# A change to a kernel

A Trainium2 kernel in Tile. Each change is traced through the code before it is run; then its result is given, and at the end why.

## The inputs

From the reference program:

~~~python
kernel_name = 'mk_sandwich_d1_jaxref_r8_e9f66d'
~~~

The reference program's inputs, by name, type and shape:

~~~text
L0_attn_x: float32 [1, 2048, 256]
L0_attn_wq_codes: float32 [256, 2048]
L0_attn_wq_scales: float32 [8, 2048]
L0_attn_bq: float32 [2048]
L0_attn_wk_codes: float32 [256, 2048]
L0_attn_wk_scales: float32 [8, 2048]
L0_attn_bk: float32 [2048]
L0_attn_wv_codes: float32 [256, 2048]
L0_attn_wv_scales: float32 [8, 2048]
L0_attn_bv: float32 [2048]
L0_attn_wo_codes: float32 [2048, 256]
L0_attn_wo_scales: float32 [64, 256]
L0_attn_bo: float32 [256]
L0_ffn_Wr: float32 [256, 8]
L0_ffn_Wg: float32 [8, 256, 176]
L0_ffn_Wu: float32 [8, 256, 176]
L0_ffn_Wd: float32 [8, 176, 256]
~~~

## The kernel

This version passes the check below.

~~~python
from contextlib import ExitStack
import concourse.bass as bass
import concourse.tile as tile
from concourse import bass_isa, mybir
from concourse.masks import make_identity
from concourse._compat import with_exitstack
F32 = mybir.dt.float32
F32R = mybir.dt.float32r
BF = mybir.dt.bfloat16
HP = mybir.dt.float16
I32 = mybir.dt.int32
U32 = mybir.dt.uint32
AF = mybir.ActivationFunctionType
ALU = mybir.AluOpType
AX = mybir.AxisListType
PSUM = bass.MemoryType.PSUM
DRAM = bass.MemoryType.DRAM
S = 2048
D = 256
NH = 16
F = NH * 128
NT = S // 128
E = 8
I = 176
EI = E * I
NCH = EI // 128
EPS = 1e-5
ISQ = 1.0 / 128.0 ** 0.5
XS = 1024.0
PS = 16384.0
POOL_COLS = 512
@with_exitstack
def sandwich(
    ctx: ExitStack,
    tc: tile.TileContext,
    x: bass.AP,
    wq_codes: bass.AP,
    wq_scales: bass.AP,
    bq: bass.AP,
    wk_codes: bass.AP,
    wk_scales: bass.AP,
    bk: bass.AP,
    wv_codes: bass.AP,
    wv_scales: bass.AP,
    bv: bass.AP,
    wo_codes: bass.AP,
    wo_scales: bass.AP,
    bo: bass.AP,
    wr: bass.AP,
    wg: bass.AP,
    wu: bass.AP,
    wd: bass.AP,
    sel: bass.AP,
    sel8: bass.AP,
    out: bass.AP,
):
    nc = tc.nc
    const = ctx.enter_context(tc.tile_pool(name="const", bufs=1))
    dram = ctx.enter_context(tc.tile_pool(name="dram", bufs=1, space=DRAM))
    ot_d = [dram.tile([128, NH, 2, 512], HP, name=f"ot_d{b}") for b in range(4)]
    nhalf = const.tile([128, 4], F32)
    nc.gpsimd.memset(nhalf, -0.5)
    bqT = const.tile([128, NH], F32)
    bkT = const.tile([128, NH], F32)
    sig = const.tile([128, 4], F32)
    def rstd_of(mv, n, pool):
        v = pool.tile([128, n], F32, name="ln_v")
        nc.vector.tensor_scalar(v, mv[:, :, 1], EPS, None, ALU.add)
        r = pool.tile([128, n], F32, name="ln_r")
        nc.gpsimd.tensor_tensor(r, v, nhalf[:, :n], ALU.pow)
        return r
    manual = ctx.enter_context(tc.manual_schedule())
    ident = const.tile([128, 128], F32)
    ident_h = const.tile([128, 128], HP)
    iota8 = const.tile([128, 8], F32)
    one3 = const.tile([3, 128], F32)
    bvT = const.tile([128, NH], F32)
    bv3 = const.tile([128, NH, 3], BF)
    crow = const.tile([128, D], F32)
    rst = const.tile([128, 2, E], F32)
    rw = const.tile([128, 2, 2, E], F32R)
    res = const.tile([128, 2, NH], F32)
    def tail_consts(i):
        if i == 0:
            nc.sync.dma_start(out=bvT, in_=bv.rearrange("(h p) -> p h", p=128))
            nc.sync.dma_start(out=crow, in_=bo.partition_broadcast(128))
            nc.sync.dma_start(out=rst, in_=wr.rearrange("(kc p) e -> p kc e", p=128))
            make_identity(nc, ident)
            nc.gpsimd.iota(iota8, [[1, 8]], base=0, channel_multiplier=0,
                           allow_small_or_imprecise_dtypes=True)
            nc.gpsimd.memset(one3, 1.0)
        else:
            nc.gpsimd.tensor_copy(ident_h, ident)
            nc.gpsimd.tensor_copy(bv3[:, :, 0], bvT)
            nc.gpsimd.tensor_tensor(res[:, 0], bvT, bv3[:, :, 0], ALU.subtract)
            nc.gpsimd.tensor_copy(bv3[:, :, 1], res[:, 0])
            nc.gpsimd.tensor_tensor(res[:, 1], res[:, 0], bv3[:, :, 1], ALU.subtract)
            nc.gpsimd.tensor_copy(bv3[:, :, 2], res[:, 1])
            nc.gpsimd.tensor_copy(rw[:, 0], rst)
            nc.gpsimd.tensor_tensor(rw[:, 1], rst, rw[:, 0].bitcast(F32), ALU.subtract)
    small = ctx.enter_context(tc.tile_pool(name="small", bufs=4))
    proj_ctx = ExitStack()
    xpool = proj_ctx.enter_context(tc.tile_pool(name="xT", bufs=1, side="right"))
    xnT = xpool.tile([128, NT, 4, 128], HP)
    wpool = proj_ctx.enter_context(tc.tile_pool(name="w", bufs=2, side="right"))
    stage = proj_ctx.enter_context(tc.tile_pool(name="stage", bufs=1, side="right"))
    W = {}
    raw = {}
    def load_w(p, which, pool, eng, sbufs=1):
        codes, scales = {
            "q": (wq_codes, wq_scales),
            "k": (wk_codes, wk_scales),
            "v": (wv_codes, wv_scales),
        }[which]
        cols = bass.ts(p, 256)
        sc = pool.tile([128, 2, 256], F32, name="st_s", bufs=sbufs)
        sv = scales.rearrange("(kc b) n -> b kc n", b=4)
        for b in range(4):
            eng.dma_start(
                out=sc[32 * b : 32 * b + 32],
                in_=sv[b : b + 1, :, cols].to_broadcast([32, 2, 256]),
            )
        cd = pool.tile([128, 2, 256], F32, name="st_c", bufs=sbufs)
        eng.dma_start(
            out=cd, in_=codes.rearrange("(kc p) n -> p kc n", p=128)[:, :, cols]
        )
        raw[(p, which)] = (sc, cd)
    def scale_s(which):
        f = sig[:, 1:2] if which == "v" else 1.0 / XS
        ps, sc, cd = raw[(0, which)]
        nc.scalar.activation(sc, ps, AF.Copy, scale=f)
        raw[(0, which)] = (sc, cd)
    def dequant(p, which):
        sc, cd = raw.pop((p, which))
        f = sig[:, 1:2] if which == "v" else 1.0 / XS
        if p > 0:
            nc.gpsimd.tensor_scalar(sc, sc, f, 1.0, ALU.mult, ALU.mult)
        w = wpool.tile([128, 2, 256], BF, name="w" + which)
        nc.gpsimd.tensor_tensor(w, cd, sc, ALU.mult)
        W[(p, which)] = w
    psS = ctx.enter_context(tc.tile_pool(name="psS", bufs=3, space=PSUM))
    psA = ctx.enter_context(tc.tile_pool(name="psA", bufs=1, space=PSUM))
    kqv = ctx.enter_context(tc.tile_pool(name="kqv", bufs=2))
    soft_ctx, pt_ctx = ExitStack(), ExitStack()
    K = {}
    Q = {}
    V = {}
    pending = []
    def flush():
        while pending:
            pending.pop(0)()
    def proj_psum(tag):
        if tag == "s":
            return psS.tile([128, 2, 512], F32, name="pjs", tag="s", bufs=3)[:, 0]
        return psA.tile([128, 512], F32, name="pj", tag=tag)
    def proj_qk(which, h, b, tag="pj"):
        w = W[(h // 2, which)]
        bias = (bqT if which == "q" else bkT)[:, h : h + 1]
        ps = proj_psum(tag)
        col = bass.ts(h % 2, 128)
        n = 0
        for kc in range(2):
            for hl in range(2):
                nc.tensor.matmul(
                    ps, w[:, kc, col], xnT[:, 4 * b : 4 * b + 4, hl * 2 + kc, :],
                    start=(n == 0), stop=(n == 3),
                )
                n += 1
        t = kqv.tile([128, 2, 512], F32R, name=which + "T", bufs=8 if which == "k" else 2)
        nc.scalar.activation(t[:, 0, :], ps, AF.Identity, bias=bias)
        pending.append(lambda: nc.vector.scalar_tensor_tensor(
            t[:, 1, :], ps, bias, t[:, 0, :].bitcast(F32), ALU.add, ALU.subtract
        ))
        (Q if which == "q" else K)[(h, b)] = t
    def proj_v(p, t0, n, tag="pj"):
        w = W[(p, "v")]
        ps = proj_psum(tag)
        for j in range(n):
            i = 0
            for kc in range(2):
                for hl in range(2):
                    nc.tensor.matmul(
                        ps[:, bass.ts(j, 256)], xnT[:, t0 + j, hl * 2 + kc, :],
                        w[:, kc, :], start=(i == 0), stop=(i == 3),
                    )
                    i += 1
        if t0 % 4 == 0:
            V[(p, t0 // 4)] = kqv.tile([128, 2, 4, 256], HP, name="v", bufs=7)
        v = V[(p, t0 // 4)]
        sl = slice(t0 % 4, t0 % 4 + n)
        psv = ps[:, : n * 256].rearrange("p (t d) -> p t d", d=256)
        nc.scalar.copy(v[:, 0, sl, :], psv)
        pending.append(lambda: nc.vector.tensor_tensor(
            v[:, 1, sl, :], psv, v[:, 0, sl, :], ALU.subtract
        ))
    with tc.tile_pool(name="start", bufs=4) as st:
        xv = x.rearrange("b (c t p) d -> p (b c) t d", p=128, t=4)
        xts = [st.tile([128, 4, D], F32, name="xt") for c in range(4)]
        s8 = st.tile([8, 2, 128], F32, bufs=1)
        smax = st.tile([128, 128], F32, bufs=1)
        sc8 = st.tile([8, 3, 256], F32, bufs=1)
        nc.sync.dma_start(out=xts[0], in_=xv[:, 0])
        nc.scalar.dma_start(
            out=smax, in_=wv_scales.rearrange("b (c n) -> (b c) n", n=128)
        )
        nc.sync.dma_start(out=xts[1], in_=xv[:, 1])
        nc.scalar.dma_start(out=s8, in_=sel8)
        nc.sync.dma_start(out=xts[2], in_=xv[:, 2])
        cds = {}
        for i, (which, codes, scales) in enumerate(
            (("k", wk_codes, wk_scales), ("q", wq_codes, wq_scales), ("v", wv_codes, wv_scales))
        ):
            nc.scalar.dma_start(out=sc8[:, i], in_=scales[:, 0:256])
            cd = st.tile([128, 2, 256], F32, name="cd0", bufs=3)
            nc.sync.dma_start(
                out=cd, in_=codes.rearrange("(kc p) n -> p kc n", p=128)[:, :, 0:256]
            )
            cds[which] = (i, cd)
            if which == "k":
                nc.sync.dma_start(out=xts[3], in_=xv[:, 3])
        nc.sync.dma_start(out=bkT, in_=bk.rearrange("(h p) -> p h", p=128))
        nc.sync.dma_start(out=bqT, in_=bq.rearrange("(h p) -> p h", p=128))
        for which, (i, cd) in cds.items():
            ps = psS.tile([128, 2, 512], F32, name="scb", tag="s", bufs=3)
            for kc in range(2):
                nc.tensor.matmul(
                    ps[:, 0, bass.ts(kc, 256)], s8[:, kc], sc8[:, i], start=True, stop=True
                )
            sc = st.tile([128, 2, 256], F32, name="sc0", bufs=3)
            raw[(0, which)] = (ps[:, 0].rearrange("p (k n) -> p k n", k=2), sc, cd)
        sm = st.tile([128, 4], F32, bufs=1)
        nc.vector.tensor_reduce(sm[:, 0:1], smax, AX.X, ALU.max)
        nc.vector.tensor_scalar(sm[:, 1:2], sm[:, 0:1], 1e-30, None, ALU.max)
        nc.gpsimd.partition_all_reduce(
            sm[:, 2:3], sm[:, 1:2], 128, bass_isa.ReduceOp.max
        )
        mvs, rs, xns, xhls = {}, {}, {}, {}
        def ln0_stats(c):
            mvs[c] = st.tile([128, 4, 2], F32, name="mv")
            bs = st.tile([128, 4, 6], F32, name="bs")
            for t in range(4):
                nc.vector.bn_stats(bs[:, t], xts[c][:, t, :])
            for t in range(4):
                nc.vector.bn_aggr(mvs[c][:, t, :], bs[:, t])
            rs[c] = rstd_of(mvs[c], 4, st)
        def ln0_norm(c):
            r2 = st.tile([128, 4], F32, name="r2")
            nc.vector.tensor_scalar(r2, rs[c], XS, None, ALU.mult)
            xn = st.tile([128, 4, D], F32, name="xn", bufs=4)
            for t in range(4):
                nc.vector.tensor_scalar(
                    xn[:, t, :], xts[c][:, t, :], mvs[c][:, t, 0:1], r2[:, t : t + 1],
                    ALU.subtract, ALU.mult,
                )
            xhl = st.tile([128, 4, 2, D], HP, name="xhl", bufs=4)
            nc.scalar.copy(xhl[:, :, 0, :], xn)
            xns[c], xhls[c] = xn, xhl
        def ln0_low(c, eng):
            eng.tensor_tensor(
                xhls[c][:, :, 1, :], xns[c], xhls[c][:, :, 0, :], ALU.subtract
            )
            nc.sync.dma_start_transpose(
                out=xnT[:, 4 * c : 4 * c + 4].rearrange("p t j q -> p (t j) q"),
                in_=xhls[c].rearrange("p t l d -> p (t l d)"),
            )
        ln0_stats(0)
        ln0_stats(1)
        nc.vector.tensor_scalar(
            sm.bitcast(I32)[:, 3:4], sm.bitcast(I32)[:, 2:3], 0x7F800000, None,
            ALU.bitwise_and,
        )
        nc.vector.tensor_scalar(sig[:, 2:3], sm[:, 3:4], 0.125, None, ALU.mult)
        nc.vector.reciprocal(sig[:, 0:1], sig[:, 2:3])
        nc.vector.tensor_scalar(sig[:, 1:2], sig[:, 0:1], 1.0 / XS, None, ALU.mult)
        scale_s("k")
        scale_s("q")
        dequant(0, "k")
        dequant(0, "q")
        ln0_norm(0)
        ln0_stats(2)
        ln0_norm(1)
        scale_s("v")
        ln0_low(0, nc.gpsimd)
        ln0_stats(3)
        dequant(0, "v")
        ln0_norm(2)
        ln0_low(1, nc.vector)
        ln0_norm(3)
        ln0_low(2, nc.vector)
        proj_qk("k", 0, 0, "s")
        ln0_low(3, nc.vector)
        proj_qk("q", 0, 0)
        flush()
        proj_qk("k", 0, 1, "s")
        flush()
        proj_v(0, 0, 2, "pv")
        proj_v(0, 2, 2)
        flush()
    pt = pt_ctx.enter_context(tc.tile_pool(name="pt", bufs=2, reuse_waits="tile"))
    soft = soft_ctx.enter_context(tc.tile_pool(name="soft", bufs=2, reuse_waits="tile"))
    PT = {}
    def scores_half(h, t, half, m):
        q = Q[(h, t // 4)]
        qc = bass.ts(t % 4, 128)
        s = psS.tile([128, 2, 512], F32, name="s")
        for j in range(2):
            k = K[(h, 2 * half + j)]
            nc.tensor.matmul(s[:, j, :], q[:, 0, qc], k[:, 0, :], start=True, stop=False)
            nc.tensor.matmul(s[:, j, :], q[:, 0, qc], k[:, 1, :], start=False, stop=False)
        for j in range(2):
            k = K[(h, 2 * half + j)]
            nc.tensor.matmul(s[:, j, :], q[:, 1, qc], k[:, 0, :], start=False, stop=True)
        nc.vector.tensor_reduce(
            m[:, half : half + 1], s.rearrange("p a b -> p (a b)"), AX.X, ALU.max
        )
        return s
    def negmax(m):
        nc.vector.tensor_scalar(
            m[:, 2:3], m[:, 0:1], m[:, 1:2], -ISQ, ALU.max, ALU.mult
        )
    def softmax(h, t, ss, m):
        p = soft.tile([128, S], F32, name="p")
        for half in range(2):
            nc.scalar.activation(
                p[:, bass.ts(half, 1024)], ss[half].rearrange("p a b -> p (a b)"),
                AF.Exp, bias=m[:, 2:3], scale=ISQ, accum_out=m[:, 3 + half : 4 + half],
            )
        return p
    def recip(m):
        nc.vector.tensor_scalar(
            m[:, 5:6], m[:, 3:4], m[:, 4:5], 1.0 / PS, ALU.add, ALU.mult
        )
        nc.vector.reciprocal(m[:, 6:7], m[:, 5:6])
    def high_part(h, t, m, p):
        ph = soft.tile([128, S], HP, name="ph", bufs=3)
        nc.scalar.activation(ph, p, AF.Copy, scale=m[:, 6:7])
        if t % 4 == 0:
            PT[(h, t // 4)] = pt.tile([128, 4, 32, 128], HP, name="pt")
        nc.sync.dma_start_transpose(
            out=PT[(h, t // 4)][:, t % 4, 0:16, :], in_=ph
        )
        return ph
    CV = S - POOL_COLS
    def low_part(h, t, m, p, ph):
        pl = soft.tile([128, S], HP, name="pl")
        nc.vector.scalar_tensor_tensor(
            pl[:, :CV], p[:, :CV], m[:, 6:7], ph[:, :CV], ALU.mult, ALU.subtract
        )
        if CV < S:
            pr = soft.tile([128, POOL_COLS], F32, name="pr", bufs=1)
            nc.gpsimd.tensor_scalar(pr, p[:, CV:], m[:, 6:7], 1.0, ALU.mult, ALU.mult)
            nc.gpsimd.tensor_tensor(pl[:, CV:], pr, ph[:, CV:], ALU.subtract)
        nc.sync.dma_start_transpose(
            out=PT[(h, t // 4)][:, t % 4, 16:32, :], in_=pl
        )
    pvps = {}
    def pv_part(h, b, c0, c1):
        d = PT[(h, b)]
        if c0 == 0:
            pvps[(h, b)] = psA.tile([128, 512], F32, name="pv")
        ps = pvps[(h, b)]
        dc = bass.ts(h % 2, 128)
        for c in range(c0, c1):
            v = V[(h // 2, c // 4)]
            vh, vl = v[:, 0, c % 4, dc], v[:, 1, c % 4, dc]
            nc.tensor.matmul(ps, vh, d[:, :, c, :], start=(c == 0), stop=False)
            nc.tensor.matmul(ps, vh, d[:, :, 16 + c, :], start=False, stop=False)
            nc.tensor.matmul(ps, vl, d[:, :, c, :], start=False, stop=(c == 15))
        if c1 == 16:
            if (h, b) == (NH - 1, 3):
                o = kqv.tile([128, 2, 512], HP, name="o_last", tag="v", bufs=7)
            else:
                o = soft.tile([128, 2, 512], HP, name="o", bufs=1)
            nc.scalar.activation(o[:, 0, :], ps, AF.Copy, scale=1.0 / PS)
            nc.vector.scalar_tensor_tensor(
                o[:, 1, :], ps, 1.0 / PS, o[:, 0, :], ALU.mult, ALU.subtract
            )
            nc.gpsimd.dma_start(out=ot_d[b][:, h], in_=o)
    QK = {0: ("q", 0, 1), 2: ("k", 1, 0), 4: ("q", 0, 2), 6: ("k", 1, 1),
          8: ("q", 0, 3), 10: ("k", 1, 2), 12: ("q", 1, 0), 14: ("k", 1, 3)}
    def fill(h, t):
        p = h // 2
        if h == 0 and t < 6:
            proj_v(0, 4 + 2 * t, 2, "pv")
        if t in QK:
            kind, dh, b = QK[t]
            if h + dh < NH:
                proj_qk(kind, h + dh, b)
        elif h % 2 == 0:
            if t in (3, 5) and h > 0:
                proj_v(p, 12 + (t - 3) // 2, 1)
            elif t == 7 and h > 0:
                proj_v(p, 14, 2)
            elif t >= 9 and p + 1 < NH // 2:
                proj_v(p + 1, (t - 9) // 2, 1)
        elif p + 1 < NH // 2:
            proj_v(p + 1, 4 + t // 2, 1)
    def pv_unit(u):
        n, e = divmod(u - PVLAG, 8)
        if 0 <= n < 4 * NH:
            pv_part(n // 4, n % 4, 2 * e, 2 * e + 2)
    wo = []
    so = wo_scales.rearrange("(h b) n -> b h n", b=4)
    co = wo_codes.rearrange("(h p) n -> p h n", p=128)
    wo_raw = {}
    def load_wo(j):
        hs = slice(4 * j, 4 * j + 4)
        sc = kqv.tile([128, 4, D], F32, name="wos", tag="kT", bufs=8)
        for b in range(4):
            nc.sync.dma_start(
                out=sc[32 * b : 32 * b + 32],
                in_=so[b : b + 1, hs].to_broadcast([32, 4, D]),
            )
        cd = kqv.tile([128, 4, D], F32, name="woc", tag="kT", bufs=8)
        nc.sync.dma_start(out=cd, in_=co[:, hs])
        wo_raw[j] = (sc, cd)
    def dequant_wo(j):
        sc, cd = wo_raw.pop(j)
        if j % 2 == 0:
            wo.append(kqv.tile([128, 8, D], BF, name="wo", tag="v", bufs=7))
        hs = slice(4 * (j % 2), 4 * (j % 2) + 4)
        nc.gpsimd.tensor_tensor(wo[j // 2][:, hs], cd, sc, ALU.mult)
    def bias_row():
        pb = psA.tile([128, 512], F32, name="pb", tag="pj")
        for h in range(NH):
            nc.tensor.matmul(
                pb[:3, :D], bv3[:, h, :], wo[h // 8][:, h % 8, :],
                start=(h == 0), stop=(h == NH - 1),
            )
        b3 = small.tile([3, D], F32, name="b3", bufs=1)
        nc.scalar.copy(b3, pb[:3, :D])
        return b3
    def bias_row2(b3):
        pb2 = psA.tile([128, 512], F32, name="pb2", tag="pj")
        nc.tensor.matmul(pb2[:, :D], one3, b3, start=True, stop=True)
        nc.vector.tensor_tensor(crow, pb2[:, :D], crow, ALU.add)
    def split_piece(dst, stg, on_pool):
        nc.scalar.copy(dst[0], stg)
        eng = nc.gpsimd if on_pool else nc.vector
        eng.tensor_tensor(dst[1], stg, dst[0].bitcast(F32), ALU.subtract)
    gu_raw = {}
    def load_gu(src, i, pool, tag, bufs, eng=None):
        kc, eh = divmod(i, 2)
        stg = pool.tile([128, 4, I], F32, name="gu_raw", tag=tag, bufs=bufs)
        (eng or nc.sync).dma_start(
            out=stg,
            in_=src.rearrange("e (kc p) i -> kc p e i", p=128)[kc][:, 4 * eh : 4 * eh + 4],
        )
        return stg
    def split_gu(dst, i, stg, on_pool):
        kc, eh = divmod(i, 2)
        cs = slice(4 * I * eh, 4 * I * eh + 4 * I)
        split_piece(
            (dst[:, 0, kc, cs], dst[:, 1, kc, cs]),
            stg.rearrange("p e i -> p (e i)"), on_pool,
        )
    OIN = {}
    def load_oi(b, half, j, tag="kT"):
        oi = kqv.tile(
            [128, 4, 2, 256], HP, name="oi", tag=tag, bufs={"kT": 8, "v": 7, "qT": 2}[tag]
        )
        nc.sync.dma_start(
            out=oi, in_=ot_d[b][:, 4 * j : 4 * j + 4, :, bass.ts(half, 256)]
        )
        OIN[(b, half, j)] = oi
    PVLAG = 13
    NS = NH * NT
    prev = None
    gw = selt = None
    gst = {}
    def late(t):
        nonlocal gw, selt
        if t < 4:
            load_wo(t)
        if 1 <= t < 5:
            dequant_wo(t - 1)
        if t == 10:
            bias_row2(gst.pop("b3"))
        if t == 9:
            gst["b3"] = bias_row()
            proj_ctx.close()
            rp = ctx.enter_context(tc.tile_pool(name="gw", bufs=1, side="right"))
            gw = rp.tile([128, 2, 2, EI], F32R)
            selt = rp.tile([16, EI], HP)
            nc.sync.dma_start(out=selt, in_=sel)
        if 10 <= t < 14:
            split_gu(gw, t - 10, gst.pop(t - 10), True)
        if 5 <= t < 9:
            gst[t - 5] = load_gu(wg, t - 5, kqv, "kT", 8)
        if t == 9:
            load_oi(0, 1, 0, "v")
        if 11 <= t < 15:
            load_oi(0, 0, t - 11)
        if t == 15:
            load_oi(0, 1, 1, "qT")
    X1 = {}
    XV = x.rearrange("b (c t p) d -> p (b c) t d", p=128, t=4)
    for g in range(NS + 2):
        h, t = divmod(g, NT)
        live = g < NS
        if live:
            if t in (0, 3, 6) and h % 2 == 0 and h + 2 < NH:
                load_w(h // 2 + 1, "vkq"[t // 3], stage, nc.sync)
            m = small.tile([128, 8], F32, name="m", bufs=6)
            s0 = scores_half(h, t, 0, m)
            if g == 0:
                proj_qk("k", 0, 2)
                proj_qk("k", 0, 3, "pv")
                flush()
        if g == NS:
            load_oi(0, 1, 2)
            load_oi(0, 1, 3)
            X1[0] = kqv.tile([128, 4, D], F32, name="x1_0", tag="kT", bufs=8)
            nc.sync.dma_start(out=X1[0], in_=XV[:, 0])
        if prev is not None:
            recip(prev[2])
        flush()
        pv_unit(2 * g)
        if prev is not None:
            hl = high_part(*prev)
        if live:
            s1 = scores_half(h, t, 1, m)
            negmax(m)
            p = softmax(h, t, (s0, s1), m)
        pv_unit(2 * g + 1)
        if prev is not None:
            low_part(*prev, hl)
        if live:
            fill(h, t)
            prev = (h, t, m, p)
        else:
            prev = None
        if h % 2 == 0 and t in (2, 5, 8) and h + 2 < NH:
            dequant(h // 2 + 1, "vkq"[t // 3])
        if h == 0 and t in (8, 9):
            tail_consts(t - 8)
        if h == NH - 1:
            late(t)
    UEND = 2 * (NS + 2)
    AT, MV, XT, CT = {}, {}, {}, {}
    OPS = {}
    def aux_psum(shape, dtype, name, tag):
        if tag == "s":
            return psS.tile(shape, dtype, name=name + "_s", tag="s", bufs=3)
        return psA.tile(shape, dtype, name=name, tag=tag)
    def op_mm(b, half, js, tag="pj"):
        if js[0] == 0:
            if half == 0:
                AT[b] = kqv.tile([128, 4, D], F32, name="at", tag="qT", bufs=2)
                MV[b] = small.tile([128, 4, 2], F32, name="mv")
            OPS[(b, half)] = aux_psum([128, 2, D], F32, "op", tag)
        ps = OPS[(b, half)]
        for j in js:
            oi = OIN.pop((b, half, j))
            for t in range(2):
                for hh in range(4):
                    for hl in range(2):
                        nc.tensor.matmul(
                            ps[:, t], oi[:, hh, hl, bass.ts(t, 128)],
                            wo[j // 2][:, 4 * (j % 2) + hh, :],
                            start=(j == 0 and t == 0 and hh == 0 and hl == 0),
                            stop=(j == 3 and t == 1 and hh == 3 and hl == 1),
                        )
        if js[-1] == 3:
            at = AT[b]
            tt = slice(2 * half, 2 * half + 2)
            nc.vector.scalar_tensor_tensor(
                at[:, tt], ps, sig[:, 2:3],
                crow.unsqueeze(1).to_broadcast([128, 2, D]), ALU.mult, ALU.add,
            )
            stats(at, MV[b], 2 * half, 2 * half + 2)
    def op_pass(b, half, tag="pj"):
        op_mm(b, half, (0, 1, 2, 3), tag)
    def stats(src, mv, t0, t1):
        bs = small.tile([128, 4, 6], F32, name="bs")
        for t in range(t0, t1):
            nc.vector.bn_stats(bs[:, t], src[:, t, :])
        for t in range(t0, t1):
            nc.vector.bn_aggr(mv[:, t, :], bs[:, t])
    def norm(dst, src, mv, r):
        for t in range(4):
            nc.vector.tensor_scalar(
                dst[:, t, :], src[:, t, :], mv[:, t, 0:1], r[:, t : t + 1],
                ALU.subtract, ALU.mult,
            )
    R1, R2, MV2 = {}, {}, {}
    def ln_a(b):
        R1[b] = rstd_of(MV[b], 4, small)
    def ln_b1(b):
        norm(AT[b], AT[b], MV[b], R1[b])
        nc.vector.tensor_tensor(X1[b], AT[b], X1[b], ALU.add)
    def ln_b2(b):
        MV2[b] = small.tile([128, 4, 2], F32, name="mv2")
        stats(X1[b], MV2[b], 0, 4)
        R2[b] = rstd_of(MV2[b], 4, small)
    def ln_c(b):
        norm(AT[b], X1[b], MV2[b], R2[b])
    def tr(b, kc, tag="pj"):
        xn = AT[b]
        if kc == 0:
            XT[b] = tl.tile([128, 2, 2, 512], F32R, name="xT", bufs=2)
        xT = XT[b]
        ps = aux_psum([128, 512], F32, "trp", tag)
        for t in range(4):
            nc.tensor.transpose(ps[:, bass.ts(t, 128)], xn[:, t, bass.ts(kc, 128)], ident)
        nc.scalar.copy(xT[:, 0, kc], ps)
        nc.vector.tensor_tensor(xT[:, 1, kc], ps, xT[:, 0, kc].bitcast(F32), ALU.subtract)
    LGT, LG, CHL = {}, {}, {}
    def router_a(b, tag="pj"):
        xT = XT[b]
        ps = aux_psum([8, 512], F32, "rp", tag)
        n = 0
        for kc in range(2):
            for a, w in ((0, 0), (1, 0), (0, 1)):
                nc.tensor.matmul(
                    ps, rw[:, w, kc, :], xT[:, a, kc, :], start=(n == 0), stop=(n == 5)
                )
                n += 1
        LGT[b] = tl.tile([8, 512], F32, name="lgT", tag="sg", bufs=3)
        nc.scalar.copy(LGT[b], ps)
    def router_b(b, tag="pj"):
        ps = aux_psum([128, 4, 8], F32, "lgp", tag)
        for t in range(4):
            nc.tensor.transpose(ps[:, t], LGT[b][:, bass.ts(t, 128)], ident[:8, :8])
        lg = small.tile([128, 4, 8], F32, name="lg", bufs=1)
        nc.vector.tensor_copy(lg, ps)
        mx = small.tile([128, 4, 8], F32, name="mx", bufs=1)
        ix = small.tile([128, 4, 8], U32, name="ix", bufs=1)
        for t in range(4):
            nc.vector.max(mx[:, t, :], lg[:, t, :])
        for t in range(4):
            nc.vector.max_index(ix[:, t, :], mx[:, t, :], lg[:, t, :])
        d12 = small.tile([128, 4, 2], F32, name="d12", bufs=1)
        nc.vector.tensor_tensor(d12[:, :, 0], mx[:, :, 0], mx[:, :, 1], ALU.subtract)
        nc.vector.tensor_tensor(d12[:, :, 1], mx[:, :, 1], mx[:, :, 0], ALU.subtract)
        w12 = small.tile([128, 4, 2], F32, name="w12", bufs=1)
        nc.scalar.activation(w12, d12, AF.Sigmoid)
        ixf = small.tile([128, 4, 2], F32, name="ixf", bufs=1)
        nc.vector.tensor_copy(ixf, ix[:, :, 0:2])
        LG[b] = (ixf, w12)
    def router_c(b):
        ixf, w12 = LG.pop(b)
        cw = small.tile([128, 2, 4, 8], F32, name="cw", bufs=1)
        chl = small.tile([128, 4, 16], HP, name="chl", bufs=1)
        for t in range(4):
            for j in range(2):
                nc.vector.tensor_scalar(
                    cw[:, j, t, :], iota8, ixf[:, t, j : j + 1], w12[:, t, j : j + 1],
                    ALU.is_equal, ALU.mult,
                )
        nc.vector.tensor_tensor(cw[:, 0], cw[:, 0], cw[:, 1], ALU.add)
        nc.vector.tensor_scalar(cw[:, 1], cw[:, 0], 4096.0, None, ALU.mult)
        nc.vector.tensor_copy(chl[:, :, 0:8], cw[:, 1])
        nc.vector.tensor_tensor(chl[:, :, 8:16], cw[:, 1], chl[:, :, 0:8], ALU.subtract)
        CHL[b] = chl
    def router_d(b):
        chl = CHL.pop(b)
        pc = psA.tile([16, 512], HP, name="pct", tag="pj")
        for t in range(4):
            nc.tensor.transpose(pc[:, bass.ts(t, 128)], chl[:, t, :], ident_h)
        CT[b] = small.tile([16, 512], HP, name="cT", bufs=2)
        nc.scalar.copy(CT[b], pc)
    HS, DPS = {}, {}
    def gate_up(b, c, before_c=None):
        cs = bass.ts(c, 128)
        xT = XT[b]
        ps = psS.tile([128, 2, 512], F32, name="gup", tag="s", bufs=3)
        for i, w in enumerate((gw, uw)):
            n = 0
            for kc in range(2):
                for a, wl in ((0, 0), (1, 0), (0, 1)):
                    nc.tensor.matmul(
                        ps[:, i], w[:, wl, kc, cs], xT[:, a, kc, :],
                        start=(n == 0), stop=(n == 5),
                    )
                    n += 1
        if before_c is not None:
            before_c()
        pc = psA.tile([128, 512], F32, name="cps", tag="pv")
        nc.tensor.matmul(pc, selt[:, cs], CT[b], start=True, stop=True)
        sg = tl.tile([128, 512], F32, name="sg", bufs=3)
        nc.scalar.activation(sg, ps[:, 0], AF.Sigmoid)
        cu = tl.tile([128, 512], F32, name="cu", bufs=2)
        nc.scalar.copy(cu, pc)
        nc.vector.tensor_tensor(sg, sg, ps[:, 0], ALU.mult)
        nc.vector.tensor_tensor(cu, cu, ps[:, 1], ALU.mult)
        nc.vector.tensor_tensor(sg, sg, cu, ALU.mult)
        hh = tl.tile([128, 2, 512], F32R, name="hh", bufs=3)
        nc.scalar.copy(hh[:, 0], sg)
        eng = nc.vector if b == 3 and c >= NCH - 2 else nc.gpsimd
        eng.tensor_tensor(hh[:, 1], sg, hh[:, 0].bitcast(F32), ALU.subtract)
        HS[(b, c)] = hh
    def down(b, c):
        hh = HS.pop((b, c))
        if c == 0:
            DPS[b] = psS.tile([128, 4, D], F32, name="dps", tag="s", bufs=3)
        dps = DPS[b]
        for t in range(4):
            tc_ = bass.ts(t, 128)
            for i, (a, w) in enumerate(((0, 0), (0, 1), (1, 0))):
                nc.tensor.matmul(
                    dps[:, t, :], hh[:, a, tc_], dw[:, w, c],
                    start=(c == 0 and t % 2 == 0 and i == 0),
                    stop=(c == NCH - 1 and t % 2 == 1 and i == 2),
                )
    YT = {}
    def fin0(b):
        y = kqv.tile([128, 4, D], F32, name="y", tag="v", bufs=7)
        nc.scalar.copy(y, DPS.pop(b))
        YT[b] = y
    MV3, R3 = {}, {}
    def fin1(b):
        MV3[b] = small.tile([128, 4, 2], F32, name="mv3")
        stats(YT[b], MV3[b], 0, 4)
        R3[b] = rstd_of(MV3[b], 4, small)
    def fin2(b):
        y = YT[b]
        norm(y, y, MV3[b], R3[b])
        nc.vector.tensor_tensor(y, y, X1[b], ALU.add)
        nc.sync.dma_start(
            out=OV[:, b], in_=y
        )
    def loads(b):
        for half in range(2):
            for j in range(4):
                load_oi(b, half, j)
    def fin_last(b):
        dps = DPS.pop(b)
        y = kqv.tile([128, 4, D], F32, name="y", tag="v", bufs=7)
        mv = small.tile([128, 4, 2], F32, name="mv3")
        stats(dps, mv, 0, 2)
        stats(dps, mv, 2, 4)
        r = rstd_of(mv, 4, small)
        for half in range(2):
            ts_ = slice(2 * half, 2 * half + 2)
            for t in range(2 * half, 2 * half + 2):
                nc.vector.tensor_scalar(
                    y[:, t, :], dps[:, t, :], mv[:, t, 0:1], r[:, t : t + 1],
                    ALU.subtract, ALU.mult,
                )
            nc.vector.tensor_tensor(y[:, ts_], y[:, ts_], X1[b][:, ts_], ALU.add)
            nc.sync.dma_start(out=OV[:, b, ts_], in_=y[:, ts_])
    OV = out.rearrange("b (c t p) d -> p (b c) t d", p=128, t=4)
    pv_unit(UEND)
    soft_ctx.close()
    nc.scalar.activation(sig[:, 3:4], sig[:, 2:3], AF.Sigmoid)
    uwp = ctx.enter_context(tc.tile_pool(name="uw", bufs=1, side="right", reuse_waits="tile"))
    ust = [load_gu(wu, i, uwp, "raw", 2) for i in range(2)]
    uw = uwp.tile([128, 2, 2, EI], F32R)
    for j in range(4):
        load_oi(1, 0, j)
    op_pass(0, 0, "s")
    op_pass(0, 1, "s")
    ln_a(0)
    ln_b1(0)
    for i in range(2):
        split_gu(uw, i, ust[i], False)
        ust.append(load_gu(wu, i + 2, uwp, "raw", 2))
    for j in range(4):
        load_oi(1, 1, j)
    ln_b2(0)
    for u in range(UEND + 1, UEND + 9):
        pv_unit(u)
    for i in range(2, 4):
        split_gu(uw, i, ust[i], True)
    ln_c(0)
    pt_ctx.close()
    tl = ctx.enter_context(tc.tile_pool(name="tl", bufs=1, reuse_waits="tile"))
    dw = tl.tile([128, 2, NCH, D], F32R)
    dsrc = wd.rearrange("e i d -> (e i) d").rearrange("(c p) d -> p c d", p=128)
    def load_d(c0):
        stg = uwp.tile([128, 4, D], F32, name="draw", tag="raw", bufs=2)
        c1 = min(c0 + 4, NCH)
        nc.sync.dma_start(out=stg[:, : c1 - c0], in_=dsrc[:, c0:c1])
        return stg, c0, c1
    def split_d(stg, c0, c1):
        split_piece((dw[:, 0, c0:c1], dw[:, 1, c0:c1]), stg[:, : c1 - c0], False)
    for b in range(1, 4):
        X1[b] = tl.tile([128, 4, D], F32, name=f"x1_{b}")
        nc.sync.dma_start(out=X1[b], in_=XV[:, b])
    d0, d1 = load_d(0), load_d(4)
    op_mm(1, 0, (0, 1), "s")
    tr(0, 0, "s")
    tr(0, 1, "s")
    op_mm(1, 0, (2, 3), "s")
    router_a(0)
    op_mm(1, 1, (0, 1), "s")
    router_b(0)
    router_c(0)
    op_mm(1, 1, (2, 3), "s")
    ln_a(1)
    router_d(0)
    ln_b1(1)
    split_d(*d0)
    d2 = load_d(8)
    ln_b2(1)
    PREP = {
        0: [ln_c],
        1: [lambda b: tr(b, 0)],
        2: [lambda b: tr(b, 1)],
        3: [router_a],
        4: [router_b],
        5: [router_c],
        6: [router_d],
    }
    PREP2 = {
        5: [lambda b: op_pass(b, 0)],
        7: [lambda b: op_pass(b, 1)],
        8: [ln_a],
        9: [ln_b1],
        10: [ln_b2],
    }
    FIN = {2: fin1, 3: fin2}
    loads(2)
    for q in range(4 * NCH + 2):
        b, c = divmod(q, NCH)
        if b < 4:
            gate_up(b, c)
        if q >= 2:
            pb, pc_ = divmod(q - 2, NCH)
            down(pb, pc_)
            if pc_ == NCH - 1 and pb < 3:
                fin0(pb)
        if b < 3:
            for f in PREP.get(c, []):
                f(b + 1)
        if q == 1:
            split_d(*d1)
        if q == 3:
            split_d(*d2)
        if b < 2:
            for f in PREP2.get(c, []):
                f(b + 2)
            if c == 8 and b == 0:
                loads(3)
        if 0 < b < 4 and c in FIN:
            FIN[c](b - 1)
    fin_last(3)
_INS = [
    "L0_attn_x", "L0_attn_wq_codes", "L0_attn_wq_scales", "L0_attn_bq",
    "L0_attn_wk_codes", "L0_attn_wk_scales", "L0_attn_bk",
    "L0_attn_wv_codes", "L0_attn_wv_scales", "L0_attn_bv",
    "L0_attn_wo_codes", "L0_attn_wo_scales", "L0_attn_bo",
    "L0_ffn_Wr", "L0_ffn_Wg", "L0_ffn_Wu", "L0_ffn_Wd",
]
def kernel(**inputs):
    import numpy as np
    import concourse.bacc as bacc
    from concourse.bass_utils import run_bass_kernel_spmd
    nc = bacc.Bacc("TRN2", target_bir_lowering=False, num_devices=1)
    arrays, args = {}, []
    def add(name, a):
        a = np.ascontiguousarray(a)
        arrays[name] = a
        args.append(
            nc.dram_tensor(name, a.shape, mybir.dt.from_np(a.dtype), kind="ExternalInput").ap()
        )
    for name in _INS:
        add(f"in_{name}", inputs[name])
    sel = np.zeros((16, EI), np.float16)
    for e in range(E):
        sel[e, e * I : (e + 1) * I] = 2.0 ** -12
        sel[8 + e, e * I : (e + 1) * I] = 2.0 ** -12
    add("const_sel", sel)
    sel8 = np.zeros((8, 2, 128), np.float32)
    for kc in range(2):
        for p in range(128):
            sel8[4 * kc + p // 32, kc, p] = 1.0
    add("const_sel8", sel8)
    args.append(nc.dram_tensor("out_0", (1, S, D), F32, kind="ExternalOutput").ap())
    with tile.TileContext(nc) as tc:
        sandwich(tc, *args)
    r = run_bass_kernel_spmd(nc, [arrays], core_ids=[0])
    return r.results[0]["out_0"]
~~~

## The check

Each version is built for the chip and then run in the instruction-level simulator with its race detector on. The run must end, and the outputs must be finite and agree with the reference within bounds. A version can fail by a data race, a semaphore race, a deadlock, NaN or inf, wrong values, a read of memory that it has not written, or a refusal by the build. The simulator fills memory that was never written with NaN and refuses most reads of bytes that still belong to an earlier tile. Tile gives a tile its slot at its first write; tiles of one tag take their slots in the order in which the code first writes them, while other ready work may be reordered; a deadlock over slots is found when the kernel is built. The race detector takes semaphore waits and drains, with what follows from them, as order. Queue order serves between TensorE's matmuls and transposes, except in the row-tile case below; on another engine it does not order a compute instruction's write after an earlier compute instruction's read, whatever the distance. It also counts as data races, when nothing orders them, two engines on one PSUM bank and 32-partition quadrant, reads included; two matmuls from different row tiles of one tiling mode into one bank and quadrant; and two Pool instructions in which different Q7 cores both read or both write the same 16 partitions, the cores being counted from each operand's start partition. A wait on an engine's compute instruction covers its earlier compute instructions. Most reads of SBUF or PSUM bytes last written under another tensor's name are refused, padding included.

## Change 1, to the kernel above

~~~diff
--- before.py
+++ after.py
@@ -790,10 +790,6 @@
     op_mm(1, 1, (2, 3), "s")
     ln_a(1)
     router_d(0)
-    ln_b1(1)
-    split_d(*d0)
-    d2 = load_d(8)
-    ln_b2(1)
     PREP = {
         0: [ln_c],
         1: [lambda b: tr(b, 0)],
@@ -810,6 +806,17 @@
         9: [ln_b1],
         10: [ln_b2],
     }
+    DS = [d0, d1]
+    FIRST = {
+        0: [lambda: split_d(*d0), lambda: DS.append(load_d(8)), lambda: ln_b1(1)],
+        1: [lambda: split_d(*d1), lambda: ln_b2(1), lambda: ln_c(1)],
+        2: [lambda: tr(1, 0)],
+        3: [lambda: split_d(*DS[2]), lambda: tr(1, 1)],
+        4: [lambda: router_a(1)],
+        5: [lambda: router_b(1)],
+        6: [lambda: router_c(1)],
+        7: [lambda: router_d(1)],
+    }
     FIN = {2: fin1, 3: fin2}
     loads(2)
     for q in range(4 * NCH + 2):
@@ -821,13 +828,12 @@
             down(pb, pc_)
             if pc_ == NCH - 1 and pb < 3:
                 fin0(pb)
-        if b < 3:
+        if b == 0:
+            for f in FIRST.get(c, []):
+                f()
+        elif b < 3:
             for f in PREP.get(c, []):
                 f(b + 1)
-        if q == 1:
-            split_d(*d1)
-        if q == 3:
-            split_d(*d2)
         if b < 2:
             for f in PREP2.get(c, []):
                 f(b + 2)
~~~

### Trace

1. The diff, hunk by hunk.
   - Hunk 1 removes `ln_b1(1)`, `split_d(*d0)`, `d2 = load_d(8)` and `ln_b2(1)` from before the loop. It touches AT[1], X1[1], dw chunks 0..3, and tag "raw" of `uwp` (bufs=2).
   - Hunk 2 adds `DS` and `FIRST`, which hold those calls plus `ln_c`, `tr`, `router_a` to `router_d` for block 1, keyed by c. The PSUM tag is "pj". `loads(2)` now stands before the moved `load_d(8)`.
   - Hunk 3 runs `FIRST` for b == 0 and `PREP` for b = 1, 2, and drops the splits at q == 1 and q == 3.

2. Are the dw chunks written before `down` reads them? `down(0, 0)` runs at q = 2, `down(0, 4)` at q = 6, `down(0, 8)` at q = 10. The splits stand at c = 0 (chunks 0..3), c = 1 (4..7) and c = 3 (8..10). In written order each split comes first, and Tile adds the waits. `DS[2]` exists at c = 3, because the `append` ran at c = 0. This closes as far as naming and dataflow go.

3. Block 1 chain. `ln_a(1)` sets R1[1] before the loop. Then come `ln_b1` at c = 0, `ln_b2` and `ln_c` at c = 1, `tr` at c = 2 and 3, and the routers at c = 4 to 7. R2[1] and MV2[1] are set in `ln_b2`, before `ln_c`. CT[1] is written at c = 7 and first read by `gate_up(1, 0)` at q = 11. The order is sound.

4. Slots of the small tags.
   - AT (tag "qT", bufs=2): AT[2] is first written at c = 5 in `op_pass(2, 0)`, and AT[0] was last read by `tr(0, 1)` before the loop.
   - XT (bufs=2): XT[1] is taken at c = 2. XT[2] comes at b = 1, c = 1, after `gate_up(0, 10)` has finished with XT[0].
   - "sg" (bufs=3): LGT[1] is written at c = 4 and read at c = 5, with only sg(5) between. sg(5) takes sg(3)'s slot.
   - CT (bufs=2): CT[2] at b = 1, c = 6 takes CT[0]'s slot, whose last read was at q = 10.

   These close.

5. PSUM "pj", one slot. At c = 5 `router_b(1)` fills it and a vector copy empties it, then `op_pass(2, 0)` takes it. At c = 7 `router_d(1)` is emptied by `nc.scalar.copy(CT[b], pc)` before `op_pass(2, 1)`. No two lives overlap in written order. This closes too.

6. Tag "raw" holds two slots, taken by d0 and d1. `load_d(8)` needs d0's slot, and `split_d(*d0)` precedes it in FIRST[0]. Taken alone this is satisfiable.

7. What now stands on the sync queue in front of `load_d(8)`? Its line is `nc.sync.dma_start(out=stg[:, : c1 - c0], ...)`. `loads(2)` is now written earlier, and its eight `load_oi` calls also use `nc.sync`. In the earlier version `load_d(8)` preceded them.

8. Can all eight of those loads start? They use tag "kT", bufs=8. X1[0] also lives there: `X1[0] = kqv.tile(..., tag="kT", bufs=8)`. Its last read is in `fin2(0)`, which runs at b = 1, c = 3, that is q = 14. The oi(0,*) and oi(1,*) tiles in "kT" are consumed before the loop by `op_pass(0, ...)` and `op_mm(1, ...)`. Seven slots are therefore free: oi(2,0,0..3) and oi(2,1,0..2) fit. The eighth, oi(2,1,3), waits until the matmuls of `op_pass(2, 0)` at c = 5 release an oi(2,0,*) slot, X1[0] being held longer still.

9. Does that wait matter? In the earlier order the only following sync work was for later use, so sync could stall until c = 5. Now `load_d(8)` queues behind the stalled load. `tc.manual_schedule()` is entered near the top of the kernel, so each engine's instructions are taken in written order.

10. Follow the scalar queue. At c = 3 FIRST runs `split_d(*DS[2])` first. `split_piece` begins with `nc.scalar.copy(dst[0], stg)`, which reads the d2 stage and must wait for the `load_d(8)` DMA. Behind it on the scalar queue is `tr(1, 1)`'s `nc.scalar.copy(xT[:, 0, kc], ps)`. The Trainium skill gives ScalarE a strict FIFO, so that copy cannot pass.

11. Follow the tensor queue. At c = 4 `gate_up(0, 4)` comes first: its cps needs only cu(3), copied by scalar ahead of the split. Then `down(0, 2)` needs hh(2), also done. Then `router_a(1)` reads `xT[:, a, kc, :]` with kc = 1, which the blocked scalar copy was to write, and its "pj" tile needs the transpose tile evacuated. The tensor queue stops there. The Trainium skill says MATMULs start and complete in program order, so the matmuls of `op_pass(2, 0)` at c = 5 cannot pass `router_a(1)`.

12. The cycle: the oi(2,1,3) load waits for `op_pass(2, 0)`; that stands behind `router_a(1)`; that waits for the scalar copy of `tr(1, 1)`; that stands behind the scalar copy of `split_d(*DS[2])`; that waits for `load_d(8)`; that stands on sync behind the oi(2,1,3) load. Could another slot be free? X1[0] is genuinely live to q = 14, and 1 + 8 = 9 tiles exceed 8 slots. Could an earlier `op_pass(2, 0)` release exist? PREP2 holds it only at c = 5. The cycle stands.

13. Weighing. Dataflow, names, PSUM and the other tags close. The moved `load_d(8)` behind `loads(2)` closes a ring over a "kT" slot and three in-order queues, which the build should find as a deadlock. An escape would be sync work reordered past the stalled load, which the manual schedule speaks against. The forecast is a deadlock.

Verdict before the run: it deadlocks (chance of passing: 8 in 100).

### Result

The version deadlocked.

~~~text
DeadlockException: Deadlock detected!
Tile oi_14602 (needed by I-14603, InstDMACopy from kernel.py::462) is waiting for a slot of tag 'kT' of pool 'kqv' (bufs=8); all of that tag's slots are held by oi_14588, oi_14590, oi_14592, oi_14594, oi_14596, oi_14598, oi_14600, x1_0_14047.
Tile rp_14812 (needed by I-14813, InstMatmult from kernel.py::615) is waiting for a slot of tag 'pj' of pool 'psA' (bufs=1); all of that tag's slots are held by trp_14768.
If the tiles on a line above must be live at the same time, raise bufs= for their tag or give some of them another tag.
  line 877, in kernel: with tile.TileContext(nc) as tc:
~~~

## Trying a fix

Step 12 found this ring. oi_14602 is oi(2,1,3), the ninth "kT" tile beside seven oi tiles and x1_0_14047; rp_14812 is `router_a(1)`, and trp_14768 is the transpose tile of `tr(1, 1)`. The repair puts `load_d(8)` ahead of `loads(2)` on sync.

~~~diff
--- before.py
+++ after.py
@@ -809,5 +809,6 @@
     DS = [d0, d1]
     FIRST = {
-        0: [lambda: split_d(*d0), lambda: DS.append(load_d(8)), lambda: ln_b1(1)],
+        0: [lambda: split_d(*d0), lambda: DS.append(load_d(8)), lambda: loads(2),
+            lambda: ln_b1(1)],
         1: [lambda: split_d(*d1), lambda: ln_b2(1), lambda: ln_c(1)],
         2: [lambda: tr(1, 0)],
@@ -819,5 +820,4 @@
     }
     FIN = {2: fin1, 3: fin2}
-    loads(2)
     for q in range(4 * NCH + 2):
         b, c = divmod(q, NCH)
~~~

`load_d(8)` then waits only for `split_d(*d0)`, which needs nothing from `loads(2)`. The eighth oi load may still stall, but `split_d(*DS[2])` and `tr(1, 1)` no longer depend on it. All eight loads remain written before `op_pass(2, 0)` at c = 5, and no tile is added. The remaining risk is a second fault hidden by the deadlock in the moved block 1 chain; its recounted slots close, so a pass is likely. Chance of passing: 91 in 100.

The patched version passed the check.

The pass confirms that with `loads(2)` written after `load_d(8)` the ring is gone and no second fault shows in the check. The patch cures the fault for the check and keeps change 1's schedule; the patched version was not run on a chip. It gives up the early issue of `loads(2)`, whose eight loads now also stand behind the wait for `split_d(*d0)`. Another place to mend, untested, is to move only the eighth load behind `load_d(8)`.

## Why change 1 failed

The rule is that, under `tc.manual_schedule()`, a DMA waiting for a slot holds every later DMA on its issuing queue, so nothing written behind it may be needed for that slot's release. It rests on step 9's reading that each engine keeps its written order under `tc.manual_schedule()`, which the deadlock and the pass both agree with. In the first passing kernel `d2 = load_d(8)` preceded `loads(2)`, so a stalled sync queue held nothing needed sooner.

On a chip. The build stops while the instructions are being ordered, so no program exists and nothing reaches a chip.

The trace in hindsight. No second fault showed after the ring was opened. Steps 7, 8 and 12 decided the case: the order on sync, then 1 + 8 = 9 tiles against 8 slots, then the ring through `router_a(1)`. The deadlock also speaks against the escape left open in step 13, sync work passing the stalled load. The patched version changes only where `loads(2)` is written, and its pass bears out step 7.

To carry over. When the order of DMAs on one issuing queue changes in a manually scheduled kernel, count the slots of every load on that queue. If one must wait for a slot, check that its release does not depend, directly or through other in-order queues, on a DMA written behind it.
